# A change to a kernel

A Trainium2 kernel in raw Bass. Each change is traced through the code before it is run; then its result is given, and at the end why.

## The inputs

From the reference program:

~~~python
kernel_name = 'mk_xattn_ffn_d1_seqx_r8_773ff0'
~~~

The reference program's inputs, by name, type and shape:

~~~text
x: float32 [8, 128, 128]
ctx_1024: float32 [8, 128, 128]
L0_xattn_Wq: float32 [128, 128]
L0_xattn_bq: float32 [128]
L0_xattn_Wk: float32 [128, 128]
L0_xattn_bk: float32 [128]
L0_xattn_Wv: float32 [128, 128]
L0_xattn_bv: float32 [128]
L0_xattn_Wo: float32 [128, 128]
L0_xattn_bo: float32 [128]
L0_ffn_ln_gamma: float32 [128]
L0_ffn_ln_beta: float32 [128]
L0_ffn_gate_w: float32 [8, 128]
L0_ffn_w1: float32 [8, 256, 128]
L0_ffn_w2: float32 [8, 128, 256]
~~~

## The kernel

This version passes the check below. Parts that the changes do not touch are left out, as marked.

~~~python
from contextlib import ExitStack
import concourse.bass as bass
from concourse import mybir
F32 = mybir.dt.float32
F32R = mybir.dt.float32r
BF16 = mybir.dt.bfloat16
I32 = mybir.dt.int32
ALU = mybir.AluOpType
ACT = mybir.ActivationFunctionType
AX_X = mybir.AxisListType.X
P = 128
B, S, D = 8, 128, 128
H, DK = 16, 8
G = H // 2
E, F = 8, 256
FH = F // P
# ... lines 17 to 20 left out
VW = DK + 1
WIN = 128
# ... lines 23 to 30 stand in the diff
        def sem(name):
# ... lines 32 to 37 stand in the diff
        gate_sb = pk[:, 3 * D + 4:3 * D + 4 + E]
        pv = sb("pv", [P, 2 * D])
        wv_sb, wo_sb = pv[:, 0:D], pv[:, D:2 * D]
        rw = sb("rw", [P, 2 * D + E * E])
        bv_sb, bo_sb = rw[:, 0:D], rw[:, D:2 * D]
        low_sb = rw[:, 2 * D:2 * D + E * E]
        id_bf = sb("id_bf", [P, P], BF16)
        ones_mat = sb("ones_mat", [P, P])
        stats1 = sb("stats1", [P, B, 6])
        mv1 = sb("mv1", [P, B, 2])
# ... lines 48 to 60 stand in the diff
        v_st = [sb(f"v_st{u}", [P, VCOLS]) for u in range(2)]
        mx = [sb(f"mx{u}", [P, 2, G]) for u in range(2)]
        nm = [sb(f"nm{u}", [P, 2, 2, G], BF16) for u in range(2)]
        nm_T = [sb(f"nm_T{u}", [4 * G, S], BF16) for u in range(2)]
        prob = [sb(f"prob{h}", [P, 2, G // 2, S]) for h in range(2)]
        rden = sb("rden", [P, 2, H // 2])
        o_n = [sb(f"o_n{u}", [P, D]) for u in range(2)]
        o_T = [sb(f"o_T{u}", [P, S]) for u in range(2)]
# ... lines 69 to 72 left out
        xf_T = sb("xf_T", [P, B * S])
        stats3 = sb("stats3", [P, B, 6])
        mv3 = sb("mv3", [P, B, 2])
        rs3 = sb("rs3", [P, 2, B])
        xf_hi = sb("xf_hi", [P, B * S], F32R)
        xf_lo = sb("xf_lo", [P, B * S], F32R)
        gb = sb("gb", [P, 2, E])
        lg = sb("lg", [P, 4, B, E])
        lmax, lsum, lrec = sb("lmax", [P, B]), sb("lsum", [P, B]), sb("lrec", [P, B])
# ... lines 82 to 94 stand in the diff
        ps_o = [ps[:, 4 + h, :] for h in range(2)]
        ps_a, ps_b = ps[:, 6, :], ps[:, 7, :]
        ps_nm = ps_a[0:4 * G, 0:S // 2].bitcast(BF16)
        ps_xT = ps_b[:, 384:512]
# ... lines 99 to 104 stand in the diff
        in_kones = sem("in_kones")
        filled_c, filled_k, filled_q, filled_v, filled_1 = sem("filled_c"), sem("filled_k"), sem("filled_q"), sem("filled_v"), sem("filled_1")
        id_ready, warm_done = sem("id_ready"), sem("warm_done")
        st1_done, mv1_done, rstd1_done, xn_done = sem("st1_done"), sem("mv1_done"), sem("rstd1_done"), sem("xn_done")
        pool_step = sem("pool_step")
        xnT_done, xnT_sb = sem("xnT_done"), sem("xnT_sb")
        proj_done = [sem(f"proj{n}_done") for n in range(4)]
        hi_done = [sem(f"hi{n}_done") for n in range(4)]
        rest_done = [sem(f"rest{n}_done") for n in range(4)]
        mid_done = [sem(f"mid{n}_done") for n in range(4)]
        lo_done = [sem(f"lo{n}_done") for n in range(4)]
        stack_k = [sem(f"stack_k{h}") for h in range(2)]
        stack_q = [sem(f"stack_q{h}") for h in range(2)]
        vproj_done, v_done = sem("vproj_done"), sem("v_done")
        v_in = [sem(f"v_in{u}") for u in range(2)]
        kst_done, qst_done = sem("kst_done"), sem("qst_done")
        row_in = [sem(f"row_in{u}") for u in range(2)]
        s_done, max_done, nmh_done, nm_done, nmT_done, nmT_sb = (
            sem(n) for n in ("s_done", "max_done", "nmh_done", "nm_done", "nmT_done", "nmT_sb"))
        t_done, p_done, av_done, rden_done, on_done = (
            sem(n) for n in ("t_done", "p_done", "av_done", "rden_done", "on_done"))
        oT_done, oT_sb, op_done, x1_done, st2_done, mv2_done, rstd2_done, xf_done, st3_done = (
            sem(n) for n in ("oT_done", "oT_sb", "op_done", "x1_done", "st2_done", "mv2_done", "rstd2_done",
# ... lines 128 to 140 stand in the diff
            if not isinstance(n, int) or n > 0:
                eng.wait_ge(s, n)
        def both(t, c):
            return 2 * t + c
        def attention_steps(step):
            def run(eng):
                for c in range(2):
                    step(0, c, c)
                with eng.Fori(1, B // 2 - 1) as t:
                    for c in range(2):
                        step(t, c, 2 + c)
# ... lines 152 to 157 stand in the diff
            for h in range(2):
                a = slice(HALF * S * h, HALF * S * (h + 1))
                sp.dma_start(x_all[:, HALF * h:HALF * (h + 1), :], x_v[:, HALF * h:HALF * (h + 1), :])\
                    .then_inc(in_x[h], 16)
                if h == 0:
                    sp.dma_start(pk[:, :], pack_k).then_inc(in_pk, 16)
                sp.dma_start(ctx_T[:, a], ctxT[:, a]).then_inc(in_ctx[h], 16)
# ... lines 165 to 170 stand in the diff
                        if seg_part[s] == want:
                            sp.wait_ge(s_ready, 1)
                            sp.wait_ge(fill, 1 + h)
                            dst = res[s:P:DK, :, HALF * h:HALF * (h + 1), :].rearrange("p g b n -> p g (b n)")
                            src = part[:, want, HALF * S * h:HALF * S * (h + 1)]
                            sp.dma_start(dst, src).then_inc(done, 16)
            segments(k_part, k_res, K_SEG_PART, 0, hi_done[0], mid_done[0], lo_done[0], filled_k, stack_k[0])
            segments(q_part, q_res, Q_SEG_PART, 0, hi_done[1], mid_done[1], lo_done[1], filled_q, stack_q[0])
            def load_v(t, c):
                u = c % 2
                after(sp, av_done, 2 * both(t, c) - 2)
                sp.dma_start(v_st[u][:, :], v_res[:, both(t, c), :]).then_inc(v_in[u], 16)
            def rows(t, c):
                u = c % 2
                sp.wait_ge(nmT_sb, both(t, c) + 1)
# ... lines 186 to 219 stand in the diff
            steps = [0]
            def chained(ins, t=None):
                steps[0] += 1
                ins.then_inc(pool_step, 1)
                pool.wait_ge(pool_step, steps[0])
            for i, value in enumerate((EPS, -0.5, -1.0)):
                nc.gpsimd.memset(consts[:, i, :], value).then_inc(filled_c, 1)
            pool.wait_ge(filled_c, 3)
            nc.gpsimd.memset(q_res[:, :, 0:HALF, :].bitcast(I32), 0).then_inc(filled_q, 1)
            def inv_root(w, var, count):
                n = w.shape[2]
                count(nc.gpsimd.tensor_tensor(w[:, 0, :], var, consts[:, 0, 0:n], ALU.add))
                return nc.gpsimd.tensor_tensor(w[:, 1, :], w[:, 0, :], consts[:, 1, 0:n], ALU.pow)
            def half1(w, h):
                return w[:, :, HALF * h:HALF * (h + 1)]
            def root1(h):
                pool.wait_ge(mv1_done, HALF * (h + 1))
                inv_root(half1(rs1, h), mv1[:, HALF * h:HALF * (h + 1), 1], chained).then_inc(rstd1_done, 1)
            root1(0)
            nc.gpsimd.memset(v_res[:, 0:HALF, :], 1.0).then_inc(filled_v, 1)
            nc.gpsimd.memset(k_res[:, :, HALF:B, :].bitcast(I32), 0).then_inc(filled_k, 1)
            pool.wait_ge(filled_k, 2)
            for j in range(2):
                nc.gpsimd.dma_start(k_res[64 * j + 6:64 * j + 8, :, :, :], ones).then_inc(in_kones, 16)
            root1(1)
            nc.gpsimd.memset(q_res[:, :, HALF:B, :].bitcast(I32), 0).then_inc(filled_q, 1)
            nc.gpsimd.memset(v_res[:, HALF:B, :], 1.0).then_inc(filled_v, 1)
            nc.gpsimd.memset(ones_mat[:, :], 1.0).then_inc(filled_1, 1)
            pool.wait_ge(xn_done, B)
            pool.wait_ge(in_rw, 16)
# ... lines 250 to 255 stand in the diff
                u = c % 2
                b = both(t, c)
                pool.wait_ge(mv2_done, b + 1)
                k = [0]
                def count(ins):
                    k[0] += 1
                    ins.then_inc(pool_step, 1)
                    pool.wait_ge(pool_step, b * CHAIN2 + (base + k[0]))
                after(pool, xf_done, b - 1)
                count(inv_root(rs2[u], mv2[u][:, 1:2], count))
                count(nc.gpsimd.tensor_tensor(rs2[u][:, 2, :], mv2[u][:, 0:1], consts[:, 2, 0:1], ALU.mult))
                nc.gpsimd.tensor_tensor(rs2[u][:, 3, :], rs2[u][:, 2, :], rs2[u][:, 1, :], ALU.mult)\
                    .then_inc(rstd2_done, 1)
                assert k[0] == CHAIN2, k[0]
            def x_lo(t, c):
                b = both(t, c)
                pool.wait_ge(xT_sb, b + 1)
                nc.gpsimd.tensor_tensor(xf_lo[:, bass.ds(b * S, S)], xf_T[:, bass.ds(b * S, S)], xf_hi[:, bass.ds(b * S, S)],
# ... lines 274 to 290 stand in the diff
                act.wait_ge(proj_done[n], 1)
                nc.scalar.activation(part[:, 0, HALF * S * h:HALF * S * (h + 1)], ps[:, bank, :], ACT.Identity,
                                     bias=bias).then_inc(hi_done[n], 1)
            def mid_part(n, part, h):
                act.wait_ge(rest_done[n], 1)
                nc.scalar.activation(part[:, 1, HALF * S * h:HALF * S * (h + 1)], rest[:, n, :],
                                     ACT.Identity).then_inc(mid_done[n], 1)
            def xnT_copy(h):
                act.wait_ge(xnT_done, h + 1)
                nc.scalar.activation(xn_T[:, HALF * S * h:HALF * S * (h + 1)], ps[:, 1 + 4 * h, :],
                                     ACT.Identity).then_inc(xnT_sb, 1)
            act.wait_ge(filled_c, 1)
            nc.scalar.activation(warm[:, :], consts[:, 0, 0:1], ACT.Exp).then_inc(warm_done, 1)
# ... lines 304 to 320 left out
            def rows_out(t, c):
# ... lines 322 to 324 left out
                nc.scalar.activation(nm_T[c % 2][:, :], ps_nm, ACT.Identity).then_inc(nmT_sb, 1)
            def oT_copy(t, c):
                b = both(t, c)
                act.wait_ge(oT_done, b + 1)
                nc.scalar.activation(o_T[c % 2][:, :], ps_oT, ACT.Identity).then_inc(oT_sb, 1)
            def x_T(t, c):
                b = both(t, c)
                act.wait_ge(xT_done, b + 1)
                nc.scalar.activation(xf_hi[:, bass.ds(b * S, S)], ps_xT, ACT.Identity).then_inc(xhi_done, 1)
                nc.scalar.activation(xf_T[:, bass.ds(b * S, S)], ps_xT, ACT.Identity).then_inc(xT_sb, 1)
            def k_copy(t, c, h):
                after(act, t_done, 2 * (both(t, c) - 2) + h + 1)
# ... lines 337 to 342 stand in the diff
            k_copy(0, 0, 0)
            k_copy(0, 0, 1)
            mid_part(2, k_part, 1)
            xnT_copy(1)
            k_copy(0, 1, 0)
            k_copy(0, 1, 1)
            hi_part(3, 5, bq_sb, q_part, 1)
# ... lines 350 to 355 stand in the diff
                    mid_part(3, q_part, 1)
                if b + 2 < B:
# ... lines 358 to 369 left out
            attention_steps(step)(act)
            last = B // 2 - 1
# ... lines 372 to 394 stand in the diff
            def stats(h):
                dve.wait_ge(in_x[h], 16)
                for b in range(HALF * h, HALF * (h + 1)):
                    nc.vector.bn_stats(stats1[:, b, :], x_all[:, b, :]).then_inc(st1_done, 1)
                for b in range(HALF * h, HALF * (h + 1)):
                    dve.wait_ge(st1_done, b + 1)
                    nc.vector.bn_aggr(mv1[:, b, :], stats1[:, b, :]).then_inc(mv1_done, 1)
            def normal(h):
                dve.wait_ge(rstd1_done, h + 1)
                for b in range(HALF * h, HALF * (h + 1)):
                    nc.vector.tensor_scalar(xn[:, b, :], x_all[:, b, :], mv1[:, b, 0:1], rs1[:, 1, b:b + 1],
                                            ALU.subtract, ALU.mult).then_inc(xn_done, 1)
# ... lines 407 to 415 left out
            def values(h):
# ... lines 417 to 419 left out
                nc.vector.tensor_tensor(
# ... lines 421 to 423 left out
                    ALU.add).then_inc(v_done, 1)
# ... lines 425 to 433 left out
            nc.vector.tensor_copy(id_bf[:, :], id_sb).then_inc(id_ready, 1)
# ... lines 435 to 438 left out
            nc.vector.tensor_scalar(gb[:, 0, :], gate_sb, gam_sb, None, ALU.mult).then_inc(gb_done, 1)
            nc.vector.tensor_scalar(gb[:, 1, :], gate_sb, bet_sb, None, ALU.mult).then_inc(gb_done, 1)
# ... lines 441 to 450 left out
            def minus(t, c):
# ... lines 452 to 455 left out
                nc.vector.tensor_scalar(nm[u][:, :, 0, :], mx[u][:, :, :], -1.0, None, ALU.mult).then_inc(nmh_done, 1)
# ... lines 457 to 460 left out
            def norm(t, c):
# ... lines 462 to 465 left out
                nc.vector.reciprocal(rden[:, :, :], acc[:, :, :, DK]).then_inc(rden_done, 1)
                dve.wait_ge(rden_done, b + 1)
                nc.vector.tensor_tensor(
                    o_n[c % 2][:, :].rearrange("p (a h d) -> p a h d", a=2, d=DK), acc[:, :, :, 0:DK],
                    rden[:, :, :].rearrange("p a (h o) -> p a h o", o=1).broadcast_to([P, 2, H // 2, DK]), ALU.mult)\
                    .then_inc(on_done, 1)
            def residual(t, c):
# ... lines 473 to 477 left out
                nc.vector.tensor_tensor(x_all[:, b, :], ps_op, x_all[:, b, :], ALU.add).then_inc(x1_done, 1)
            def stats_x1(t, c):
# ... lines 480 to 483 left out
                nc.vector.bn_stats(stats2[u][:, :], x_all[:, b, :]).then_inc(st2_done, 1)
                dve.wait_ge(xb_done, 1)
                dve.wait_ge(st2_done, b + 1)
                nc.vector.bn_aggr(mv2[u][:, :], stats2[u][:, :]).then_inc(mv2_done, 1)
            def stats_xf(t, c):
                b = both(t, c)
# ... lines 490 to 503 stand in the diff
            maxima(0, 1, 0)
            maxima(0, 1, 1)
            minus(0, 1)
# ... lines 507 to 512 stand in the diff
                    q_copy(t, c + 2, 0)
                if b >= 1:
# ... lines 515 to 524 left out
                    stats_x1(t, c - 1)
                if b >= 2:
# ... lines 527 to 613 stand in the diff
                nc.tensor.matmul(ps[:, bank, :], w, src[:, HALF * S * h:HALF * S * (h + 1)],
                                 start=True, stop=True).then_inc(proj_done[n], 1)
            def turn(h):
                for b in range(HALF * h, HALF * (h + 1)):
                    pe.wait_ge(xn_done, b + 1)
                    i = b % HALF
                    last = nc.tensor.transpose(ps[:, 1 + 4 * h, 128 * i:128 * i + 128], xn[:, b, :], id_sb)
                last.then_inc(xnT_done, 1)
            def vproj(h):
                for b in range(HALF * h, HALF * (h + 1)):
                    i = b % HALF
                    last = nc.tensor.matmul(ps[:, 3 + 4 * h, 128 * i:128 * i + 128], ctx_T[:, S * b:S * b + S],
                                            wv_sb, start=True, stop=True)
                last.then_inc(vproj_done, 1)
# ... lines 628 to 643 left out
            def scores(t, c, h):
# ... lines 645 to 649 left out
                for i in range(4):
                    for j in range(2):
                        last = nc.tensor.matmul(ps_s[:, j, i, :], q_st[u][rows64(j), 4 * h + i, :],
                                                k_st[u][rows64(j), 4 * h + i, :], start=True, stop=True)
                last.then_inc(s_done, 1)
            def scores_T(t, c, h):
# ... lines 656 to 660 left out
                for i in range(4):
                    for j in range(2):
                        last = nc.tensor.matmul(ps_t[:, j, i, :], k_st[u][rows64(j), 4 * h + i, :],
                                                q_st[u][rows64(j), 4 * h + i, :], start=True, stop=True)
                last.then_inc(t_done, 1)
# ... lines 666 to 669 left out
            def products(t, c, h, at=None, between=None):
# ... lines 671 to 676 left out
                for i in range(8):
# ... lines 678 to 680 left out
                    last = nc.tensor.matmul(ps_o[h][:, VW * i:VW * i + WIN], prob[h][:, head % 2, head // 2 % 4, :],
                                            v_st[c % 2][:, VW * head:VW * head + WIN], start=True, stop=True)
                last.then_inc(av_done, 1)
            def out_T(t, c):
                b = both(t, c)
                pe.wait_ge(on_done, b + 1)
                after(pe, x1_done, b)
                nc.tensor.transpose(ps_oT, o_n[c % 2][:, :], id_sb).then_inc(oT_done, 1)
            def out_proj(t, c):
                pe.wait_ge(oT_sb, both(t, c) + 1)
                nc.tensor.matmul(ps_op, o_T[c % 2][:, :], wo_sb, start=True, stop=True).then_inc(op_done, 1)
            def turn_x(t, c, ahead):
# ... lines 693 to 698 stand in the diff
            scores(0, 1, 0)
# ... lines 700 to 705 stand in the diff
                else:
                    products(t, c - 1, 1, 2 if b + 1 < B else None, lambda: minus_T(t, c + 1))
# ... lines 708 to 716 left out
                        scores(t, c + 2, 1)
                products(t, c, 0, 4, between)
# ... lines 719 to 782 stand in the diff
    import concourse.bacc as bacc
    from concourse.bass_utils import run_bass_kernel_spmd as run
    a = {k: np.asarray(v) for k, v in inputs.items()}
    head_major = lambda w: w.reshape(w.shape[0], G, 2, DK).transpose(0, 2, 3, 1).reshape(w.shape[0], D)
    arrays = {
        "x": a["x"],
        "ctxT": a["ctx_1024"].reshape(B * S, D).T,
# ... lines 790 to 794 left out
        "row": np.concatenate([a["L0_xattn_bv"], a["L0_xattn_bo"],
                               np.tril(np.ones((E, E), np.float32), -1).reshape(-1)])[None, :],
        "w1T": a["L0_ffn_w1"].transpose(0, 2, 1),
        "w2T": a["L0_ffn_w2"].transpose(0, 2, 1).reshape(E, FH, P, D).transpose(0, 2, 1, 3),
        "ones": np.ones((2, B * G * S), np.float32).astype(ml_dtypes.bfloat16),
    }
    arrays = {k: np.ascontiguousarray(v) for k, v in arrays.items()}
# ... lines 802 to 808 stand in the diff
~~~

## The check

Each version is built for the chip and then run in the instruction-level simulator with its race detector on. The run must end, and the outputs must be finite and agree with the reference within bounds. A version can fail by a data race, a semaphore race, a deadlock, NaN or inf, wrong values, a read of memory that it has not written, or a refusal by the build. The simulator fills memory that was never written with NaN and refuses most reads of bytes that still belong to an earlier tile.

## Change 1, to the kernel above

~~~diff
--- before.py
+++ after.py
@@ -23,8 +23,10 @@
 VCOLS = H * VW + WIN - VW
 HALF = 4
 CH = 2
+CB = B // CH
+N = CB * S
 UNITS = E * CH
-def build(nc, x, ctxT, pack_k, pack_v, row, w1T, w2T, ones, out):
+def build(nc, x, ctxT, pack_k, pack_v, row, w1T, w2T, ones, comb_d, out):
     with ExitStack() as ctx:
         def sb(name, shape, dt=F32):
             return ctx.enter_context(nc.sbuf_tensor(name, shape, dt))
@@ -32,6 +34,14 @@
             return ctx.enter_context(nc.semaphore(name))
         x_all = sb("x_all", [P, B, D])
         ctx_T = sb("ctx_T", [P, B * S])
+        xn = sb("xn", [P, B, D])
+        xn_T = sb("xn_T", [P, B * S])
+        k_part = sb("k_part", [P, 3, B * S], BF16)
+        q_part = sb("q_part", [P, 3, B * S], BF16)
+        rest = sb("rest", [P, 4, HALF * S])
+        h_sb = [rest[:, FH * u:FH * (u + 1), :] for u in range(2)]
+        h_hi = [sb(f"h_hi{u}", [P, FH, N], F32R) for u in range(2)]
+        h_lo = [sb(f"h_lo{u}", [P, FH, N], F32R) for u in range(2)]
         pk = sb("pk", [P, 3 * D + 4 + E])
         wk_sb, wq_sb, id_sb = (pk[:, D * i:D * i + D] for i in range(3))
         bk_sb, bq_sb, gam_sb, bet_sb = (pk[:, 3 * D + i:3 * D + i + 1] for i in range(4))
@@ -48,13 +58,9 @@
         consts = sb("consts", [P, 3, B])
         warm = sb("warm", [P, 1])
         rs1 = sb("rs1", [P, 2, B])
-        xn = sb("xn", [P, B, D])
-        xn_T = sb("xn_T", [P, B * S])
-        k_part = sb("k_part", [P, 3, B * S], BF16)
-        q_part = sb("q_part", [P, 3, B * S], BF16)
-        rest = sb("rest", [P, 4, HALF * S])
         k_res = sb("k_res", [P, G, B, S], BF16)
         q_res = sb("q_res", [P, G, B, S], BF16)
+        cb = k_res[:, :, :, :].rearrange("p g b n -> p (g b n)").bitcast(F32).rearrange("p (e n) -> p e n", n=N)
         v_res = sb("v_res", [P, B, VCOLS])
         k_st = [sb(f"k_st{u}", [P, G, S], BF16) for u in range(2)]
         q_st = [sb(f"q_st{u}", [P, G, S], BF16) for u in range(2)]
@@ -82,13 +88,12 @@
         pr = sb("pr", [P, B, E])
         rk = sb("rk", [P, 2, B, E, E])
         rank = sb("rank", [P, B, E])
-        comb = sb("comb", [P, B, E])
-        w1_raw = [sb(f"w1_raw{u}", [P, F]) for u in range(2)]
-        w1_hi = [sb(f"w1_hi{u}", [P, F], F32R) for u in range(2)]
-        w1_lo = [sb(f"w1_lo{u}", [P, F], F32R) for u in range(2)]
-        w2_sb = [sb(f"w2_sb{u}", [P, FH, D]) for u in range(2)]
-        h_sb = [sb(f"h_sb{u}", [P, FH, 512]) for u in range(2)]
-        cw = [sb(f"cw{u}", [P, B]) for u in range(2)]
+        comb = sb("comb", [P, CH, E, CB])
+        comb_T = [sb(f"comb_T{ch}", [CB * E, S]) for ch in range(CH)]
+        w1_raw, w2_raw = sb("w1_raw", [P, E, F]), sb("w2_raw", [P, E, FH, D])
+        w1_hi, w1_lo = sb("w1_hi", [P, E, F], F32R), sb("w1_lo", [P, E, F], F32R)
+        w2_hi, w2_lo = sb("w2_hi", [P, E, FH, D], F32R), sb("w2_lo", [P, E, FH, D], F32R)
+        y_T = [sb(f"y_T{ch}", [P, N]) for ch in range(CH)]
         ps = ctx.enter_context(nc.psum_tensor("ps", [P, 8, 512], F32))
         ps_s = ps[:, 0:2, :].rearrange("p j (g n) -> p j g n", n=S)
         ps_t = ps[:, 2:4, :].rearrange("p j (g n) -> p j g n", n=S)
@@ -99,6 +104,8 @@
         ps_oT, ps_op = ps_b[:, 0:128], ps_b[:, 128:256]
         ps_lg = ps_a[:, 256:256 + B * E]
         ps_gs = ps_a[:, 384:384 + 2 * E]
+        ps_cT = ps_a[0:CB * E, 0:S]
+        ps_y = ps_b
         in_x = [sem(f"in_x{h}") for h in range(2)]
         in_ctx = [sem(f"in_ctx{h}") for h in range(2)]
         in_pk, in_pv, in_rw = sem("in_pk"), sem("in_pv"), sem("in_rw")
@@ -128,13 +135,15 @@
                              "xf_done", "st3_done"))
         xT_done, xT_sb, xhi_done, xlo_done, xb_done = sem("xT_done"), sem("xT_sb"), sem("xhi_done"), sem("xlo_done"), sem("xb_done")
         gb_done = sem("gb_done")
+        rank_done = sem("rank_done")
         mv3_done, rstd3_done, lg_mm, gate_step, lexp_done, comb_done = (
             sem(n) for n in ("mv3_done", "rstd3_done", "lg_mm", "gate_step", "lexp_done", "comb_done"))
-        w1_in = [sem(f"w1_in{u}") for u in range(2)]
-        w2_in = [sem(f"w2_in{u}") for u in range(2)]
-        w1h_done, w1l_done = sem("w1h_done"), sem("w1l_done")
-        f1_done, gelu_done, f2_done, cw_done, acc_done = (
-            sem(n) for n in ("f1_done", "gelu_done", "f2_done", "cw_done", "acc_done"))
+        w1_in, w2_in, wh_done, w1_done, w2_done = (sem(n) for n in ("w1_in", "w2_in", "wh_done", "w1_done", "w2_done"))
+        cT_done, cT_sb, comb_out = sem("cT_done"), sem("cT_sb"), sem("comb_out")
+        cb_in = sem("cb_in")
+        f1_done, gelu_done, hw_done, hhi_done, hlo_done, hlo_pool, f2_done, yT_sb, y_done, acc_done = (
+            sem(n) for n in ("f1_done", "gelu_done", "hw_done", "hhi_done", "hlo_done", "hlo_pool", "f2_done",
+                             "yT_sb", "y_done", "acc_done"))
         out_done = sem("out_done")
         block = ctx.enter_context(nc.Block())
         def after(eng, s, n):
@@ -152,6 +161,7 @@
                 for c in range(2):
                     step(B // 2 - 1, c, B - 2 + c)
             return run
+        GATE_STEPS, GATE_EXP = 14, 7
         @block.sync
         def _(sp):
             x_v = x.rearrange("b s d -> s b d")
@@ -165,6 +175,7 @@
                 if h == 0:
                     sp.dma_start(pv[:, :], pack_v).then_inc(in_pv, 16)
                     sp.dma_start(rw[:, :], row.broadcast_to([P, 2 * D + E * E])).then_inc(in_rw, 16)
+            sp.dma_start(w1_raw[:, :, :], w1T.rearrange("e c f -> c e f")).then_inc(w1_in, 16)
             def segments(part, res, seg_part, h, hi, rst, lo, fill, done):
                 for want, (s_ready) in ((0, hi), (1, rst), (2, lo)):
                     for s in range(SEGS):
@@ -186,34 +197,37 @@
                 for j in range(2):
                     sp.dma_start(q_st[u][64 * j + 6:64 * j + 8, :, :],
                                  nm_T[u][2 * G * j:2 * G * (j + 1), :]).then_inc(row_in[u], 16)
-            def weights_load(t, u):
-                e = 2 * t + u
-                after(sp, w1l_done, e - 1)
-                sp.dma_start(w1_raw[u][:, :], w1T[e, :, :]).then_inc(w1_in[u], 16)
-                after(sp, f2_done, CH * (e - 1))
-                sp.dma_start(w2_sb[u][:, :, :], w2T[e, :, :, :]).then_inc(w2_in[u], 16)
             sp.wait_ge(v_done, 1)
             load_v(0, 0)
             load_v(0, 1)
+            sp.dma_start(w2_raw[:, :, :, :].rearrange("p e f n -> p e (f n)"),
+                         w2T.rearrange("e p f n -> p e (f n)")).then_inc(w2_in, 16)
             segments(k_part, k_res, K_SEG_PART, 1, hi_done[2], mid_done[2], lo_done[2], filled_k, stack_k[1])
             rows(0, 0)
             rows(0, 1)
             segments(q_part, q_res, Q_SEG_PART, 1, hi_done[3], mid_done[3], lo_done[3], filled_q, stack_q[1])
             sp.wait_ge(v_done, 2)
-            for u in range(2):
-                weights_load(0, u)
             def step(t, c, b):
                 if 1 <= b < B - 1:
                     rows(t, c + 1)
                     load_v(t, c + 1)
             attention_steps(step)(sp)
-            with sp.Fori(1, E // 2) as t:
-                for u in range(2):
-                    weights_load(t, u)
+            for ch in range(CH):
+                sp.wait_ge(cT_sb, ch + 1)
+                sp.dma_start(comb_d[ch], comb_T[ch][:, :]).then_inc(comb_out, 16)
+                sp.wait_ge(comb_out, 16 * (ch + 1))
+                for pair in range(E // 2):
+                    n = E // 2 * ch + pair
+                    after(sp, hw_done, 2 * (n - E // 2) + 2)
+                    a = slice(2 * pair, 2 * pair + 2)
+                    src = comb_d[ch:ch + 1, 2 * CB * pair:2 * CB * (pair + 1), :].rearrange("o r n -> o (r n)")
+                    sp.dma_start(cb[:, a, :].rearrange("p e n -> p (e n)"),
+                                 src.broadcast_to([P, 2 * N])).then_inc(cb_in, 16)
+                    sp.wait_ge(cb_in, 16 * (n + 1))
             out_v = out.rearrange("b s d -> s b d")
             for ch in range(CH):
-                sp.wait_ge(acc_done, UNITS - CH + ch + 1)
-                sp.dma_start(out_v[:, 4 * ch:4 * ch + 4, :], x_all[:, 4 * ch:4 * ch + 4, :]).then_inc(out_done, 16)
+                sp.wait_ge(acc_done, ch + 1)
+                sp.dma_start(out_v[:, CB * ch:CB * (ch + 1), :], x_all[:, CB * ch:CB * (ch + 1), :]).then_inc(out_done, 16)
             sp.wait_ge(out_done, 16 * CH)
         @block.gpsimd
         def _(pool):
@@ -250,6 +264,20 @@
             nc.gpsimd.tensor_tensor(x_all[:, :, :], x_all[:, :, :],
                                     bo_sb.rearrange("p (o d) -> p o d", o=1).broadcast_to([P, B, D]),
                                     ALU.add).then_inc(xb_done, 1)
+            def split(hi, lo, raw, n, done):
+                nc.gpsimd.tensor_copy(hi, raw).then_inc(wh_done, 1)
+                pool.wait_ge(wh_done, n)
+                nc.gpsimd.tensor_tensor(lo, raw, hi, ALU.subtract).then_inc(done, 1)
+            def split1(e):
+                split(w1_hi[:, e, :], w1_lo[:, e, :], w1_raw[:, e, :], e + 1, w1_done)
+            def split2(e):
+                split(w2_hi[:, e, :, :], w2_lo[:, e, :, :], w2_raw[:, e, :, :], E + e + 1, w2_done)
+            pool.wait_ge(w1_in, 16)
+            for e in range(E):
+                split1(e)
+            pool.wait_ge(w2_in, 16)
+            for e in range(E // 2):
+                split2(e)
             base = steps[0]
             CHAIN2 = 3
             def root2(t, c):
@@ -274,17 +302,38 @@
                                         ALU.subtract).then_inc(xlo_done, 1)
             for c in range(2):
                 root2(0, c)
-            with pool.Fori(1, B // 2) as t:
+            with pool.Fori(1, B // 2 - 1) as t:
                 for c in range(2):
                     x_lo(t, c - 2)
                     root2(t, c)
-            x_lo(B // 2 - 1, 0)
+            last = B // 2 - 1
+            def root3(b0, b1):
+                pool.wait_ge(mv3_done, b1)
+                inv_root(rs3[:, :, b0:b1], mv3[:, b0:b1, 1], chained).then_inc(rstd3_done, 1)
+            steps[0] = base + (B - 2) * CHAIN2
+            root3(0, CB)
+            base += 1
+            x_lo(last, -2)
+            root2(last, 0)
+            x_lo(last, -1)
+            root2(last, 1)
             steps[0] = base + B * CHAIN2
-            pool.wait_ge(mv3_done, B - 1)
-            inv_root(rs3[:, :, 0:B - 1], mv3[:, 0:B - 1, 1], chained).then_inc(rstd3_done, 1)
-            pool.wait_ge(mv3_done, B)
-            inv_root(rs3[:, :, B - 1:B], mv3[:, B - 1:B, 1], chained).then_inc(rstd3_done, 1)
-            x_lo(B // 2 - 1, 1)
+            for e in range(E // 2, E):
+                split2(e)
+            x_lo(last, 0)
+            root3(CB, B - 1)
+            root3(B - 1, B)
+            x_lo(last, 1)
+            def low_pool(t, u):
+                k = 2 * t + u
+                pool.wait_ge(hhi_done, k + 1)
+                nc.gpsimd.tensor_tensor(h_lo[u][:, 1, :], h_sb[u][:, 1, :], h_hi[u][:, 1, :], ALU.subtract)\
+                    .then_inc(hlo_pool, 1)
+            for u in range(2):
+                low_pool(0, u)
+            with pool.Fori(1, UNITS // 2) as t:
+                for u in range(2):
+                    low_pool(t, u)
         @block.scalar
         def _(act):
             def hi_part(n, bank, bias, part, h):
@@ -337,6 +386,10 @@
                 a = slice(4 * h, 4 * h + 4)
                 nc.scalar.activation(k_st[c % 2][:, a, :], k_res[:, a, both(t, c), :], ACT.Identity)\
                     .then_inc(kst_done, 1)
+            def exp_gate(ch):
+                a = slice(CB * ch, CB * (ch + 1))
+                act.wait_ge(gate_step, GATE_STEPS * ch + GATE_EXP)
+                nc.scalar.activation(pr[:, a, :], lg[:, 0, a, :], ACT.Exp).then_inc(lexp_done, 1)
             hi_part(2, 4, bk_sb, k_part, 1)
             act.wait_ge(stack_k[0], 16 * SEGS)
             act.wait_ge(in_kones, 32)
@@ -350,6 +403,8 @@
             rows_out(0, 0)
             def step(t, c, b):
                 exps(t, c, 0)
+                if b == B - 1:
+                    exp_gate(0)
                 if b + 1 < B:
                     rows_out(t, c + 1)
                 if b == 0:
@@ -372,23 +427,40 @@
             second_norm(last, 0)
             x_T(last, 0)
             oT_copy(last, 1)
+            def gelu(t, u):
+                k = 2 * t + u
+                act.wait_ge(f1_done, k + 1)
+                after(act, hlo_done, k - 1)
+                after(act, hlo_pool, k - 1)
+                nc.scalar.activation(h_sb[u][:, :, :], ps[:, 2 * u:2 * u + 2, :], ACT.Gelu).then_inc(gelu_done, 1)
+            def high(t, u):
+                k = 2 * t + u
+                act.wait_ge(hw_done, k + 1)
+                after(act, f2_done, k - 1)
+                nc.scalar.activation(h_hi[u][:, :, :], h_sb[u][:, :, :], ACT.Identity).then_inc(hhi_done, 1)
+            gelu(0, 0)
+            gelu(0, 1)
             second_norm(last, 1)
             x_T(last, 1)
-            def gelu(t, n):
-                k = 4 * t + n
-                act.wait_ge(f1_done, k + 1)
-                after(act, f2_done, k - 1)
-                nc.scalar.activation(h_sb[n % 2][:, :, :], ps[:, 2 * (n % 2):2 * (n % 2) + 2, :], ACT.Gelu)\
-                    .then_inc(gelu_done, 1)
-            gelu(0, 0)
-            gelu(0, 1)
-            act.wait_ge(gate_step, 7)
-            nc.scalar.activation(pr[:, :, :], lg[:, 0, :, :], ACT.Exp).then_inc(lexp_done, 1)
-            gelu(0, 2)
-            gelu(0, 3)
-            with act.Fori(1, E // 2) as t:
-                for n in range(4):
-                    gelu(t, n)
+            high(0, 0)
+            for k in range(2, 4):
+                gelu(k // 2, k % 2)
+                high((k - 1) // 2, (k - 1) % 2)
+            exp_gate(1)
+            def out_copy(ch):
+                act.wait_ge(f2_done, E * (ch + 1))
+                nc.scalar.activation(y_T[ch][:, :], ps[:, 4 + ch, :], ACT.Identity).then_inc(yT_sb, 1)
+            def unit(t, u):
+                gelu(t, u)
+                high(t if u else t - 1, 1 - u)
+            for t0, t1 in ((2, E // 2 + 1), (E // 2 + 1, UNITS // 2)):
+                with act.Fori(t0, t1) as t:
+                    for u in range(2):
+                        unit(t, u)
+                if t1 < UNITS // 2:
+                    out_copy(0)
+            high(UNITS // 2 - 1, 1)
+            out_copy(1)
         @block.vector
         def _(dve):
             nc.vector.memset(k_res[:, :, 0:HALF, :].bitcast(I32), 0).then_inc(filled_k, 1)
@@ -490,14 +562,61 @@
                 dve.wait_ge(xb_done, 1)
                 dve.wait_ge(xf_done, b + 1)
                 nc.vector.bn_stats(stats3[:, b, :], xf[c % 2][:, :]).then_inc(st3_done, 1)
-            def weights_split(t, u):
-                e = 2 * t + u
-                dve.wait_ge(w1_in[u], 16 * (t + 1))
-                after(dve, f1_done, CH * (e - 1))
-                nc.vector.tensor_copy(w1_hi[u][:, :], w1_raw[u][:, :]).then_inc(w1h_done, 1)
-                dve.wait_ge(w1h_done, e + 1)
-                nc.vector.tensor_tensor(w1_lo[u][:, :], w1_raw[u][:, :], w1_hi[u][:, :], ALU.subtract)\
-                    .then_inc(w1l_done, 1)
+            def aggregate(b0, b1):
+                for b in range(b0, b1):
+                    dve.wait_ge(st3_done, b + 1)
+                    nc.vector.bn_aggr(mv3[:, b, :], stats3[:, b, :]).then_inc(mv3_done, 1)
+            steps = [0]
+            def chained(ins):
+                steps[0] += 1
+                ins.then_inc(gate_step, 1)
+                dve.wait_ge(gate_step, steps[0])
+            def over_e(a):
+                return a.rearrange("p (b o) -> p b o", o=1).broadcast_to([P, CB, E])
+            def over_b(a):
+                return a.rearrange("p (o e) -> p o e", o=1).broadcast_to([P, CB, E])
+            def gate_logits(ch):
+                a = slice(CB * ch, CB * (ch + 1))
+                dve.wait_ge(mv3_done, CB * (ch + 1))
+                dve.wait_ge(lg_mm, ch + 1)
+                chained(nc.vector.tensor_tensor(lg[:, 1, a, :], mv3[:, a, 0:1].broadcast_to([P, CB, E]),
+                                                over_b(ps_gs[:, 0:E]), ALU.mult))
+                chained(nc.vector.tensor_tensor(lg[:, 2, a, :], ps_lg.rearrange("p (b e) -> p b e", e=E)[:, a, :],
+                                                lg[:, 1, a, :], ALU.subtract))
+                dve.wait_ge(rstd3_done, 1 + 2 * ch)
+                chained(nc.vector.tensor_tensor(lg[:, 1, a, :], lg[:, 2, a, :], over_e(rs3[:, 1, a]), ALU.mult))
+                chained(nc.vector.tensor_tensor(lg[:, 2, a, :], lg[:, 1, a, :], over_b(ps_gs[:, E:2 * E]), ALU.add))
+                chained(nc.vector.tensor_reduce(lmax[:, a], lg[:, 2, a, :], AX_X, ALU.max))
+                chained(nc.vector.tensor_tensor(lg[:, 3, a, :], lg[:, 2, a, :], over_e(lmax[:, a]), ALU.subtract))
+                chained(nc.vector.tensor_copy(lg[:, 0, a, :], lg[:, 3, a, :]))
+                assert steps[0] == GATE_STEPS * ch + GATE_EXP
+            def gate_weights(ch):
+                a = slice(CB * ch, CB * (ch + 1))
+                dve.wait_ge(lexp_done, ch + 1)
+                chained(nc.vector.tensor_reduce(lsum[:, a], pr[:, a, :], AX_X, ALU.add))
+                chained(nc.vector.reciprocal(lrec[:, a], lsum[:, a]))
+                chained(nc.vector.tensor_tensor(lg[:, 1, a, :], pr[:, a, :], over_e(lrec[:, a]), ALU.mult))
+                prob_e = lg[:, 1, a, :]
+                mine = prob_e.rearrange("p b (e o) -> p b e o", o=1).broadcast_to([P, CB, E, E])
+                their = prob_e.rearrange("p b (o e) -> p b o e", o=1).broadcast_to([P, CB, E, E])
+                nc.vector.tensor_tensor(rk[:, 0, a, :, :], their, mine, ALU.is_gt).then_inc(gate_step, 1)
+                steps[0] += 1
+                chained(nc.vector.tensor_tensor(rk[:, 1, a, :, :], their, mine, ALU.is_equal))
+                low_b = low_sb.rearrange("p (o n) -> p o n", o=1).broadcast_to([P, CB, E * E])
+                eq = rk[:, 1, a, :, :].rearrange("p b a c -> p b (a c)")
+                gt = rk[:, 0, a, :, :].rearrange("p b a c -> p b (a c)")
+                chained(nc.vector.tensor_tensor(eq, eq, low_b, ALU.mult))
+                chained(nc.vector.tensor_tensor(gt, gt, eq, ALU.add))
+                nc.vector.tensor_reduce(rank[:, a, :], rk[:, 0, a, :, :], AX_X, ALU.add).then_inc(rank_done, 1)
+                dve.wait_ge(rank_done, ch + 1)
+                nc.vector.scalar_tensor_tensor(out=comb[:, ch, :, :].rearrange("p e b -> p b e"),
+                                               in0=rank[:, a, :], scalar=1.5,
+                                               in1=lg[:, 1, a, :],
+                                               op0=ALU.is_lt, op1=ALU.mult).then_inc(comb_done, 1)
+                assert steps[0] == GATE_STEPS * (ch + 1)
+            def comb_out_copy(ch):
+                dve.wait_ge(cT_done, ch + 1)
+                nc.vector.tensor_copy(comb_T[ch][:, :], ps_cT).then_inc(cT_sb, 1)
             maxima(0, 0, 0)
             maxima(0, 0, 1)
             minus(0, 0)
@@ -507,6 +626,10 @@
             parts(3, 5, bq_sb, q_part, 1)
             values(1)
             def step(t, c, b):
+                if b == B - 2:
+                    aggregate(0, CB)
+                if b == B - 1:
+                    gate_logits(0)
                 if b + 2 < B:
                     if b == 1:
                         dve.wait_ge(stack_q[1], 16 * SEGS)
@@ -527,87 +650,54 @@
                     stats_xf(t, c - 2)
             attention_steps(step)(dve)
             last = B // 2 - 1
-            for u in range(2):
-                weights_split(0, u)
+            gate_weights(0)
             norm(last, 1)
+            comb_out_copy(0)
             stats_xf(last, 0)
-            for b in range(B - 1):
-                dve.wait_ge(st3_done, b + 1)
-                nc.vector.bn_aggr(mv3[:, b, :], stats3[:, b, :]).then_inc(mv3_done, 1)
+            aggregate(CB, B - 1)
             residual(last, 1)
             stats_x1(last, 1)
+            def weigh(t, u, ch):
+                k = 2 * t + u
+                dve.wait_ge(gelu_done, k + 1)
+                if u == 0:
+                    dve.wait_ge(cb_in, 16 * t + 16)
+                w = cb[:, bass.ds(k - E * ch, 1), :].broadcast_to([P, FH, N])
+                nc.vector.tensor_tensor(h_sb[u][:, :, :], h_sb[u][:, :, :], w, ALU.mult).then_inc(hw_done, 1)
+            def low(t, u):
+                k = 2 * t + u
+                dve.wait_ge(hhi_done, k + 1)
+                nc.vector.tensor_tensor(h_lo[u][:, 0, :], h_sb[u][:, 0, :], h_hi[u][:, 0, :], ALU.subtract)\
+                    .then_inc(hlo_done, 1)
+            def unit(t, u, ch):
+                weigh(t, u, ch)
+                low(t if u else t - 1, 1 - u)
+            weigh(0, 0, 0)
             stats_xf(last, 1)
-            dve.wait_ge(st3_done, B)
-            nc.vector.bn_aggr(mv3[:, B - 1, :], stats3[:, B - 1, :]).then_inc(mv3_done, 1)
-            steps = [0]
-            def chained(ins):
-                steps[0] += 1
-                ins.then_inc(gate_step, 1)
-                dve.wait_ge(gate_step, steps[0])
-            def over_e(a):
-                return a.rearrange("p (b o) -> p b o", o=1).broadcast_to([P, B, E])
-            def over_b(a):
-                return a.rearrange("p (o e) -> p o e", o=1).broadcast_to([P, B, E])
-            dve.wait_ge(mv3_done, B)
-            dve.wait_ge(lg_mm, 1)
-            chained(nc.vector.tensor_tensor(lg[:, 1, :, :], mv3[:, :, 0:1].broadcast_to([P, B, E]), over_b(ps_gs[:, 0:E]), ALU.mult))
-            chained(nc.vector.tensor_tensor(lg[:, 2, :, :], ps_lg.rearrange("p (b e) -> p b e", e=E),
-                                            lg[:, 1, :, :], ALU.subtract))
-            dve.wait_ge(rstd3_done, 2)
-            chained(nc.vector.tensor_tensor(lg[:, 1, :, :], lg[:, 2, :, :], over_e(rs3[:, 1, :]), ALU.mult))
-            chained(nc.vector.tensor_tensor(lg[:, 2, :, :], lg[:, 1, :, :], over_b(ps_gs[:, E:2 * E]), ALU.add))
-            chained(nc.vector.tensor_reduce(lmax[:, :], lg[:, 2, :, :], AX_X, ALU.max))
-            chained(nc.vector.tensor_tensor(lg[:, 3, :, :], lg[:, 2, :, :], over_e(lmax[:, :]), ALU.subtract))
-            chained(nc.vector.tensor_copy(lg[:, 0, :, :], lg[:, 3, :, :]))
-            dve.wait_ge(lexp_done, 1)
-            chained(nc.vector.tensor_reduce(lsum[:, :], pr[:, :, :], AX_X, ALU.add))
-            chained(nc.vector.reciprocal(lrec[:, :], lsum[:, :]))
-            chained(nc.vector.tensor_tensor(lg[:, 1, :, :], pr[:, :, :], over_e(lrec[:, :]), ALU.mult))
-            prob_e = lg[:, 1, :, :]
-            mine = prob_e.rearrange("p b (e o) -> p b e o", o=1).broadcast_to([P, B, E, E])
-            their = prob_e.rearrange("p b (o e) -> p b o e", o=1).broadcast_to([P, B, E, E])
-            nc.vector.tensor_tensor(rk[:, 0, :, :, :], their, mine, ALU.is_gt).then_inc(gate_step, 1)
-            nc.vector.tensor_tensor(rk[:, 1, :, :, :], their, mine, ALU.is_equal).then_inc(gate_step, 1)
-            steps[0] += 2
-            dve.wait_ge(gate_step, steps[0])
-            low_b = low_sb.rearrange("p (o n) -> p o n", o=1).broadcast_to([P, B, E * E])
-            eq = rk[:, 1, :, :, :].rearrange("p b a c -> p b (a c)")
-            gt = rk[:, 0, :, :, :].rearrange("p b a c -> p b (a c)")
-            chained(nc.vector.tensor_tensor(eq, eq, low_b, ALU.mult))
-            chained(nc.vector.tensor_tensor(gt, gt, eq, ALU.add))
-            chained(nc.vector.tensor_reduce(rank[:, :, :], rk[:, 0, :, :, :], AX_X, ALU.add))
-            nc.vector.scalar_tensor_tensor(out=comb[:, :, :].rearrange("p b e -> p (b e)"),
-                                           in0=rank[:, :, :].rearrange("p b e -> p (b e)"), scalar=1.5,
-                                           in1=lg[:, 1, :, :].rearrange("p b e -> p (b e)"),
-                                           op0=ALU.is_lt, op1=ALU.mult).then_inc(comb_done, 1)
-            dve.wait_ge(comb_done, 1)
-            def weigh(t, u):
-                e = 2 * t + u
-                after(dve, acc_done, CH * (e - 1))
-                nc.vector.tensor_copy(cw[u][:, :], comb[:, :, e]).then_inc(cw_done, 1)
-                dve.wait_ge(cw_done, e + 1)
-            def accumulate(t, n):
-                k = 4 * t + n
-                u, ch = n // 2, n % 2
-                dve.wait_ge(f2_done, k + 1)
-                after(dve, acc_done, k - 1)
-                for i in range(4):
-                    tile = 4 * ch + i
-                    last = nc.vector.scalar_tensor_tensor(
-                        out=x_all[:, tile, :], in0=ps[:, 4 + n % 2, 128 * i:128 * i + 128],
-                        scalar=cw[u][:, tile:tile + 1], in1=x_all[:, tile, :], op0=ALU.mult, op1=ALU.add)
-                last.then_inc(acc_done, 1)
-            def experts(t, more):
-                for n in range(4):
-                    if n % 2 == 0:
-                        weigh(t, n // 2)
-                    accumulate(t, n)
-                    if n % 2 == 0 and more:
-                        weights_split(t + 1, n // 2)
-            experts(0, True)
-            with dve.Fori(1, E // 2 - 1) as t:
-                experts(t, True)
-            experts(E // 2 - 1, False)
+            aggregate(B - 1, B)
+            weigh(0, 1, 0)
+            low(0, 0)
+            gate_logits(1)
+            unit(1, 0, 0)
+            unit(1, 1, 0)
+            gate_weights(1)
+            with dve.Fori(2, E // 2) as t:
+                for u in range(2):
+                    unit(t, u, 0)
+            comb_out_copy(1)
+            unit(E // 2, 0, 1)
+            unit(E // 2, 1, 1)
+            def add_out(ch):
+                dve.wait_ge(y_done, ch + 1)
+                a = slice(CB * ch, CB * (ch + 1))
+                nc.vector.tensor_tensor(x_all[:, a, :], ps_y.rearrange("p (b d) -> p b d", d=D), x_all[:, a, :],
+                                        ALU.add).then_inc(acc_done, 1)
+            add_out(0)
+            with dve.Fori(E // 2 + 1, UNITS // 2) as t:
+                for u in range(2):
+                    unit(t, u, 1)
+            low(UNITS // 2 - 1, 1)
+            add_out(1)
         @block.tensor
         def _(pe):
             def proj(n, bank, w, src, h):
@@ -693,6 +783,21 @@
                 pe.wait_ge(xf_done, both(t, c) + 1)
                 pe.wait_ge(x1_done, both(t, c) + ahead)
                 nc.tensor.transpose(ps_xT, xf[c % 2][:, :], id_sb).then_inc(xT_done, 1)
+            def gate_products(b0, b1):
+                if b0 == 0:
+                    pe.wait_ge(nmT_sb, B)
+                    pe.wait_ge(filled_1, 1)
+                    pe.wait_ge(gb_done, 2)
+                    nc.tensor.matmul(ps_gs, ones_mat[:, :], gb[:, :, :], start=True, stop=True)
+                for b in range(b0, b1):
+                    pe.wait_ge(xT_sb, b + 1)
+                    last = nc.tensor.matmul(ps_lg[:, E * b:E * b + E], xf_T[:, S * b:S * b + S], gb[:, 0, :],
+                                            start=True, stop=True)
+                return last
+            def comb_turn(ch):
+                pe.wait_ge(comb_done, ch + 1)
+                nc.tensor.transpose(ps_cT, comb[:, ch, :, :].rearrange("p e b -> p (e b)"), id_sb)\
+                    .then_inc(cT_done, 1)
             scores(0, 0, 0)
             scores(0, 0, 1)
             pe.wait_ge(id_ready, 1)
@@ -700,6 +805,8 @@
             minus_T(0, 0)
             scores(0, 1, 1)
             def step(t, c, b):
+                if b == B - 1:
+                    gate_products(0, CB).then_inc(lg_mm, 1)
                 scores_T(t, c, 0)
                 if b == 0:
                     minus_T(t, c + 1)
@@ -719,64 +826,64 @@
                 if b >= 2:
                     turn_x(t, c - 2, 2)
             attention_steps(step)(pe)
-            def first(t, n):
-                k = 4 * t + n
-                u, ch = (n // 2) % 2, n % 2
-                e = 2 * t + n // 2
-                pe.wait_ge(w1l_done, e + 1)
+            def first(k):
+                ch, e = divmod(k, E)
+                pe.wait_ge(w1_done, e + 1)
                 after(pe, gelu_done, k - 1)
-                a = slice(512 * ch, 512 * ch + 512)
+                a = slice(N * ch, N * (ch + 1))
                 for fh in range(FH):
                     w = slice(P * fh, P * fh + P)
                     for i, (l, r) in enumerate(((w1_lo, xf_hi), (w1_hi, xf_lo), (w1_hi, xf_hi))):
-                        last = nc.tensor.matmul(ps[:, 2 * (n % 2) + fh, :], l[u][:, w], r[:, a],
+                        last = nc.tensor.matmul(ps[:, 2 * (k % 2) + fh, :], l[:, e, w], r[:, a],
                                                 start=(i == 0), stop=(i == 2))
                 last.then_inc(f1_done, 1)
-            def second(t, n):
-                k = 4 * t + n
-                u = n // 2
-                pe.wait_ge(gelu_done, k + 1)
-                if n % 2 == 0:
-                    pe.wait_ge(w2_in[u], 16 * (t + 1))
-                after(pe, acc_done, k - 1)
-                for i in range(4):
-                    for fh in range(FH):
-                        last = nc.tensor.matmul(ps[:, 4 + n % 2, 128 * i:128 * i + 128],
-                                                h_sb[n % 2][:, fh, 128 * i:128 * i + 128], w2_sb[u][:, fh, :],
-                                                start=(fh == 0), stop=(fh == FH - 1))
+            def second(k):
+                ch, e = divmod(k, E)
+                u = k % 2
+                pe.wait_ge(w2_done, e + 1)
+                pe.wait_ge(hlo_done, k + 1)
+                pe.wait_ge(hlo_pool, k + 1)
+                for fh in range(FH):
+                    for i, (l, r) in enumerate(((w2_hi, h_hi), (w2_lo, h_hi), (w2_hi, h_lo))):
+                        last = nc.tensor.matmul(ps[:, 4 + ch, :], l[:, e, fh, :], r[u][:, fh, :],
+                                                start=(e == 0 and fh == 0 and i == 0),
+                                                stop=(e == E - 1 and fh == FH - 1 and i == 2))
                 last.then_inc(f2_done, 1)
+            def out_turn(ch):
+                pe.wait_ge(yT_sb, ch + 1)
+                after(pe, acc_done, ch)
+                for i in range(CB):
+                    last = nc.tensor.transpose(ps_y[:, D * i:D * i + D], y_T[ch][:, S * i:S * i + S], id_sb)
+                last.then_inc(y_done, 1)
             last = B // 2 - 1
-            def logits(b):
-                pe.wait_ge(xT_sb, b + 1)
-                return nc.tensor.matmul(ps_lg[:, E * b:E * b + E], xf_T[:, S * b:S * b + S], gb[:, 0, :],
-                                        start=True, stop=True)
             products(last, 1, 1)
             turn_x(last, 0, 1)
+            comb_turn(0)
             pe.wait_ge(max_done, 2 * B)
-            pe.wait_ge(xlo_done, B // CH)
-            first(0, 0)
+            pe.wait_ge(xlo_done, CB)
+            first(0)
             pe.wait_ge(xT_sb, B - 1)
             out_T(last, 1)
-            pe.wait_ge(filled_1, 1)
-            pe.wait_ge(gb_done, 2)
-            nc.tensor.matmul(ps_gs, ones_mat[:, :], gb[:, :, :], start=True, stop=True)
+            pe.wait_ge(cT_sb, 1)
+            gate_products(CB, B - 1)
             out_proj(last, 1)
-            for b in range(B - 1):
-                logits(b)
+            first(1)
+            first(2)
             turn_x(last, 1, 1)
-            logits(B - 1).then_inc(lg_mm, 1)
-            pe.wait_ge(xlo_done, B)
-            for n in range(4):
-                first(0, n + 1)
-                second(0, n)
-            with pe.Fori(1, E // 2 - 1) as t:
-                for n in range(4):
-                    first(t, n + 1)
-                    second(t, n)
-            for n in range(4):
-                if n < 3:
-                    first(E // 2 - 1, n + 1)
-                second(E // 2 - 1, n)
+            gate_products(B - 1, B).then_inc(lg_mm, 1)
+            pe.wait_ge(on_done, B)
+            pe.wait_ge(xT_sb, B)
+            for k in range(UNITS):
+                second(k)
+                if k == 4:
+                    comb_turn(1)
+                if k + 3 == E:
+                    pe.wait_ge(xlo_done, B)
+                if k + 3 < UNITS:
+                    first(k + 3)
+                if k == E:
+                    out_turn(0)
+            out_turn(1)
 def kernel(**inputs):
     import ml_dtypes
     import numpy as np
@@ -802,7 +909,8 @@
     nc = bacc.Bacc("TRN2", target_bir_lowering=False, num_devices=1)
     args = {k: nc.dram_tensor(f"in_{k}", v.shape, mybir.dt.from_np(v.dtype), kind="ExternalInput").ap()
             for k, v in arrays.items()}
+    comb_d = nc.dram_tensor("comb_T_dram", (CH, CB * E, S), F32, kind="Internal").ap()
     out = nc.dram_tensor("out", (B, S, D), F32, kind="ExternalOutput").ap()
-    build(nc, out=out, **args)
+    build(nc, comb_d=comb_d, out=out, **args)
     r = run(nc, [{f"in_{k}": v for k, v in arrays.items()}], core_ids=[0])
     return r.results[0]["out"]
~~~

### Trace

1. The diff, in order.
- Constants: `CB=4`, `N=512`; new DRAM `comb_d` [2,32,128].
- SBUF: `h_sb` becomes halves of `rest`; `h_hi/h_lo` (F32R), full `w1_*`, `w2_*`, `comb_T`, `y_T` are new; `cb` is `k_res` seen as F32.
- PSUM: `ps_cT` in bank 6, `ps_y` is bank 7.
- Semaphores: `rank_done`, `wh_done`, `cT_*`, `comb_out`, `cb_in`, `hw/hhi/hlo/hlo_pool`, `yT_sb`, `y_done`.
- SP: whole weight loads, comb round trip through DRAM, two outputs.
- Pool: weight splits, `root3` in three pieces, `low_pool`.
- ACT: `exp_gate`, `gelu`, `high`, `out_copy`.
- DVE: gate per half, `weigh`, `low`, `add_out`.
- PE: `gate_products`, `comb_turn`, `first`, `second`, `out_turn`.

2. Space. Added bytes per partition: `h_hi`+`h_lo` 16384, raw weights 16384, hi/lo weights 32768, `y_T` 4096, `comb_T` 1024, in all 70656; removed about 16448. The printed old tensors, without the old expert buffers, come to about 124000, so about 195000 against about 208 KiB usable. The four hidden lines hold small tiles such as `xf`, about 1 KiB. It fits.

3. `cb` shape: `k_res` has 8*8*128 = 8192 bf16, which is 4096 fp32 = 8 * 512. Are `k_res` readers finished before the first broadcast? SP waits `cT_sb` 1, from DVE after `cT_done`, from PE `comb_turn(0)`, which follows `scores` of batch 7 on PE; these consume the last `k_copy`. Since `k_copy` reads `k_res` on ACT and signals `kst_done`, every reader is behind. The `ones` DMA is waited by ACT with `in_kones` 32. Closed.

4. `cb` reuse in half 1. SP at n=4 waits `hw_done` 2*(0)+2 = 2, units 0 and 1, which read `cb[0:2]`; n=7 waits 8. DVE `weigh` waits `cb_in` 16*t+16: unit 8 (t=4) waits 80, which is n=4. SP waits after each broadcast, so only one DMA is in flight and the count cannot be met by a later one, the hazard the Trainium skill's DMA page describes. The DRAM write is followed by `comb_out` before the reads. Row order of `comb` is (e b), and a pair reads 8 rows as [2, 512] = (e, b*S+s), matching h columns. Closed.

5. `h_sb` over `rest`. ACT `gelu(0,0)` overwrites `rest[0:2]`. Earlier readers are `mid_part` on ACT and the low parts on DVE. SP's `segments` waits those, the stacks feed scores, and PE's `first(0)` follows `max_done` 16. `f1_done` carries that to ACT. Closed.

6. Pool counts. `root1` twice leaves `steps` = 2 = `base`. The loop t=1..2 takes b to 5: 2+18 = 20. `root3(0,CB)` increments to 21, and `steps[0] = base + (B-2)*CHAIN2` plus one waits 21. `base += 1` gives 3, so `root2` of b=6 waits 18+3+1 = 22. The end is 27 = 3+24. `wh_done`: split1 waits 1..8, split2 waits 9..16. These agree.

7. Can `root3(0,CB)` block? It waits `mv3_done` 4, from DVE `aggregate(0, CB)` at step 6. `stats_xf` of batch 3 runs in step 5 and needs `xf_done` 4 from `rstd2_done` 4, already given. Closed.

8. Early gate. PE at step 7 waits `nmT_sb` 8 (ACT `rows_out` in step 6) and `gb_done` 2, then writes bank 6, its `ps_lg` products each behind `xT_sb`, up to 4 (`turn_x` of 3 in PE step 5). The hidden ACT lines place `x_T`; batch 3 precedes batch 6 there. DVE waits `lg_mm` 1, `rstd3_done` 1, and reaches `gate_step` 7; ACT `exp_gate(0)` waits 7. ACT's `exps` before it needs only `scores_T` of step 7, which PE reaches after its gate products. No cycle.

9. Gate step count: logits 7; weights lsum, lrec, product, gt, eq, mult, add give 14. gt is unwaited but the next wait is for the sum of both. `rank` has its own wait before `comb`, which matters since the Trainium skill's VectorE page says DRAIN does not make a same-engine read-after-write safe. Half 1 waits 21 in ACT, right.

10. Bank 6 collisions. PE `comb_turn(0)` waits `comb_done`, after DVE's reads of logits. DVE reads `ps_cT`, and PE waits `cT_sb` 1 before `gate_products(CB, B-1)`. Between, PE writes banks 0, 1 and 7. Does the transpose's bit clearing harm `ps_gs` at columns 384? The Trainium skill's PSUM page says `first_mm` clears bits, not data, so DVE still reads the sums. For half 1, `comb_turn(1)` waits `comb_done` 2. Closed.

11. The tail as a cycle hunt. DVE: `norm(7)`, `comb_out_copy(0)`, residual, `stats_x1(7)`, then `weigh(0,0,0)` before `stats_xf(last,1)`. `weigh` needs `gelu_done` 1: ACT `gelu(0,0)` follows `oT_copy(7)`, which needs PE `out_T`, after `first(0)` (`xlo_done` 4). `gelu(0,1)` needs `first(1)`, after `out_proj`. ACT then does `second_norm(7)`, PE passes `first(2)` on `gelu_done` 1 and reaches `turn_x(7)`. DVE `low(0,0)` needs `hhi_done` 1, after `x_T(7)`. `gate_logits(1)` needs `rstd3_done` 3; Pool gets `mv3_done` 8 from `aggregate(B-1,B)`. All advance.

12. Steady state. `second(k)` needs `hlo_done` k+1; `low(k)` follows `weigh(k+1)`, which needs `gelu(k+1)`, which needs `first(k+1)`, issued before `second(k)` since firsts run up to k+2 ahead. Slots: `gelu(k)` waits low and low_pool of k-2 before overwriting `h_sb[u]`; `high(k)` waits `f2_done` k-1 before `h_hi[u]`; the `h_lo` writers wait `hhi_done` k+1 and inherit it. Middle trip k=7: `weigh(8)` needs `cb_in` 80, needing `comb_turn(1)` after `second(4)`; `low(4)` is in unit k=5, before `comb_out_copy(1)`. Closed.

13. Half boundary. ACT's first loop t=2..4 ends with `gelu(9)`, `high(8)`, then `out_copy(0)` waits `f2_done` 8. PE: `second(8)` needs `low(8)`, in unit 9, before `add_out(0)`. `first(11)` needs `gelu_done` 10, given. `out_turn(0)` needs `yT_sb` 1. Then DVE adds. Last trips: k=15 `low`, `high`, `low_pool` exist once each; `out_copy(1)` waits 16.

14. PSUM accumulation. Bank 4 holds all of half 0 with a single start at e=0, fh=0, i=0; bank 5 half 1. Nothing else writes bank 4 between: firsts use 0..3, turns 6 and 7. Before `second(0)`, `on_done` 8 frees banks 4 and 5, `xT_sb` 8 frees bank 7. ACT reads bank 4 while PE writes 5. `first(1)` enters banks 2, 3 after `products(last, 1, 1)`; its `p_done` wait is in hidden lines, but it consumes `prob[1]` of the last batch, which the last `exps` writes.

15. Operands and values. Pool touches only SBUF. Outputs span 512 fp32, one bank. The y layout is [d, b*S+s], transposed to [s,d] and added to `x_all`. The gate weight is applied before the linear second product, which is equivalent. The three F32R products drop only lo*lo.

16. No fault was found. The riskiest new access is the broadcast into `cb` over `k_res`, closed by `sp.wait_ge(cT_sb, ch + 1)` and `after(sp, hw_done, 2 * (n - E // 2) + 2)`. The remaining risk lies in hidden lines and in the long ordering of the tail. The forecast is a pass.

Verdict before the run: it passes the check (chance of passing: 86 in 100).

### Result

The version passed the check.

## Why change 1 passed

A near version failed with a semaphore race:

~~~text
SemaphoreRace: DVE (I-1178) waits for semaphore $195 cb_in >= 16, which can be met by SP (I-201) (incremented it to 16) and also by SP (I-207) (incremented it to 112): on hardware the wait may pass after either.
~~~

From that version to this one (the hunks that bear on the fault; 3 others are left out):

~~~diff
--- before.py
+++ after.py
@@ -217,8 +217,12 @@
                 sp.dma_start(comb_d[ch], comb_T[ch][:, :]).then_inc(comb_out, 16)
                 sp.wait_ge(comb_out, 16 * (ch + 1))
-                for e in range(E):
-                    after(sp, hw_done, E * (ch - 1) + e + 1)
-                    src = comb_d[ch].rearrange("(b e) n -> e b n", e=E)[e:e + 1].broadcast_to([P, CB, S])
-                    sp.dma_start(cb[:, e, :].rearrange("p (b n) -> p b n", n=S), src).then_inc(cb_in, 16)
+                for pair in range(E // 2):
+                    n = E // 2 * ch + pair
+                    after(sp, hw_done, 2 * (n - E // 2) + 2)
+                    a = slice(2 * pair, 2 * pair + 2)
+                    src = comb_d[ch:ch + 1, 2 * CB * pair:2 * CB * (pair + 1), :].rearrange("o r n -> o (r n)")
+                    sp.dma_start(cb[:, a, :].rearrange("p e n -> p (e n)"),
+                                 src.broadcast_to([P, 2 * N])).then_inc(cb_in, 16)
+                    sp.wait_ge(cb_in, 16 * (n + 1))
             out_v = out.rearrange("b s d -> s b d")
             for ch in range(CH):
@@ -657,5 +661,6 @@
                 k = 2 * t + u
                 dve.wait_ge(gelu_done, k + 1)
-                dve.wait_ge(cb_in, 16 * k + 16)
+                if u == 0:
+                    dve.wait_ge(cb_in, 16 * t + 16)
                 w = cb[:, bass.ds(k - E * ch, 1), :].broadcast_to([P, FH, N])
                 nc.vector.tensor_tensor(h_sb[u][:, :, :], h_sb[u][:, :, :], w, ALU.mult).then_inc(hw_done, 1)
~~~

The change could most easily have broken where DVE decides that a slice of `cb` has landed. All eight broadcasts, four per half, increment the one semaphore `cb_in`. `sp.wait_ge(cb_in, 16 * (n + 1))` after each DMA keeps a single one in flight, so the count 16 can only mean pair 0. `weigh` then waits `16 * t + 16` at `u == 0`, and pair t covers units 2t and 2t+1.

The near version issued one DMA per expert with no wait on `cb_in` between them. In half 0 its `after(sp, hw_done, E * (ch - 1) + e + 1)` asks for 0 or less and emits nothing, so eight DMAs were in flight together. The message names this: `cb_in >= 16` can be met by I-201, which brought it to 16, and by I-207, which brought it to 112, the seventh increment of 16. I-201 and I-207 are likely the first and seventh broadcasts.

The rule comes from the message. The Trainium skill's DMA page (DMA: Bandwidth & Descriptors) agrees: with two DMAs in flight on one semaphore, early engine completions of the later one can fill the count. What the near version would read on a chip was not run.

The trace in hindsight. The forecast was right. Step 4 decided it: "only one DMA is in flight and the count cannot be met by a later one". Its numbers recount: n=4 waits `hw_done` 2, n=7 waits 8, and unit 8 waits `cb_in` 80. The pass settles, for the simulator, the doubts left by hidden lines: the small tiles in step 2, the low-part readers of `rest` in step 5, the place of `x_T` in step 8, and the `p_done` wait in step 14. Those steps rested partly on left-out lines.

To carry over. When a change feeds a consumer through several DMAs that increment one semaphore, check for each wait that every DMA it does not count is ordered after the full count of those it does count, or after the wait itself, or that every DMA in flight has its own semaphore. A guard such as `after` that emits nothing for a count of 0 or less gives no ordering in the first round.
